# A change to a kernel

A Trainium2 kernel in raw Bass. Each change is traced through the code before it is run; then its result is given, and at the end why.

## The kernel

This version passes the check below. Parts that the changes do not touch are left out, as marked.

~~~python
import concourse.bass as bass
from concourse import mybir
from contextlib import ExitStack
F32, BF16 = mybir.dt.float32, mybir.dt.bfloat16
I32, U32 = mybir.dt.int32, mybir.dt.uint32
ALU = mybir.AluOpType
ACT = mybir.ActivationFunctionType
AX = mybir.AxisListType.X
def reach(eng, sem, value):
    if value > 0:
        eng.wait_ge(sem, value)
def moe_attention_kernel(nc, x, w_qkv, w_o, centroids, ln_g, ln_b, w1, b1, w2, b2, out):
    B, L, D = x.shape
    E, F, _ = w1.shape
    P = 128
    H = 16
    DK = D // H
    NCH = L // P
    NT = B * NCH
    NTOK = B * L
    HALF = B // 2
    NQ = NT // HALF
    G = 4
    J = H // G
# ... lines 25 to 31 left out
    BATCH = G * HALF
    NB = NT // BATCH
    CH = 64
    NC = P // CH
    PAIRS = J // 2
    LATE = 9
    RT = 72
    assert RT >= NTOK // P + 1
    PAIR = 2
    NH = NT // PAIR
    ROUTED = LATE * HALF // PAIR
# ... lines 43 to 53 left out
    with ctx:
# ... lines 55 to 59 left out
        def s(name):
            if name not in S:
                S[name] = sem(name)
            return S[name]
# ... lines 64 to 79 left out
        ident = sb("ident", [P, P])
# ... lines 81 to 111 left out
        GW = 64
        state = sb("state", [P, B, GW])
        smid = sb("smid", [P, HALF, GW])
        dstate = sb("dstate", [P, NC, HALF, GW])
# ... lines 116 to 119 left out
        affT = sb("affT", [P, HALF * P])
        aff = sb("aff", [P, NT, E])
        rt1 = sb("rt1", [P, BATCH, E])
        rank = sb("rank", [P, BATCH, E])
        scan = sb("scan", [P, 2, BATCH, E], BF16)
        total = sb("total", [P, NT, E], BF16)
# ... lines 126 to 130 left out
        onesb = sb("onesb", [P, P], BF16)
# ... lines 132 to 135 left out
        cnt_i = sb("cnt_i", [P, E], I32)
        before = sb("before", [P, E, E])
# ... lines 138 to 157 left out
        yb = room[:, 2 * F + DEEP * D:2 * F + DEEP * D + 2 * D].rearrange("p (a d) -> p a d", a=2)
        BANK = 512
        sc = ctx.enter_context(nc.psum_tensor("sc", [P, G * BANK], F32))
# ... lines 161 to 167 stand in the diff
                           ap=[[2 * NC * HALF * G * PAIRS * SW, CH], [PAIRS * SW, HALF * G], [SW + DK, PAIRS], [1, DK]])
        def values_of(up, c):
            return vp[CH * c:CH * (c + 1), :].rearrange("p (q j d) -> p q j d", j=J, d=DK)[:, :, 2 * up:2 * up + 2, :]
        def by_act(h):
            return 1 if h < ROUTED else 0
        def inner(k):
            return SC[2 + k % 2] if k else FA
        def out_early(n):
            return n % 2 == 1 and n < 9
        block = ctx.enter_context(nc.Block())
        def expert_registers(eng):
            return [eng.alloc_register(f"expert{j}") for j in range(RING + 4)]
        def load_experts(eng, regs, i):
            eng.load(regs, eid_i[0:1, RING * i:RING * i + RING + 4])
            return [eng.snap(r, min_val=0, max_val=E - 1) for r in regs]
        @block.sync
        def _(sp):
# ... lines 185 to 204 left out
            def fill_tails():
# ... lines 206 to 208 left out
                regs = [sp.alloc_register(f"tail{e}") for e in range(E)]
# ... lines 210 to 227 left out
            def store_quad(n):
                c, half = n // 2, n % 2
                sp.wait_ge(s("res_ready"), n + 1)
# ... lines 231 to 256 left out
            sp.wait_ge(s("eid_ready"), 1)
            sp.wait_ge(s("tails"), 16 * (E + 1))
            for a in range(2):
                sp.wait_ge(s(f"scattered{a}"), 16 * NT // 2)
# ... lines 261 to 268 left out
        def _(pool):
            pool.memset(ident[:, :], 0.0).then_inc(s("pool_c"), 1)
# ... lines 271 to 299 left out
            pool.wait_ge(s("vz_zero1"), NC)
            sent = [0]
            def ln_norm(st, tiles):
# ... lines 303 to 309 left out
            def values_own(n):
                pool.wait_ge(s("v_sb"), n + 1)
                reach(pool, s("av_ps"), 2 * (n - 1))
# ... lines 313 to 318 stand in the diff
                pool.tensor_copy(own_columns(1, n % 2, 1), values_of(1, 1)).then_inc(s("vz_own"), 1)
                pool.wait_ge(s("vz_own"), n + 1)
            def mask_scores(h):
                pool.wait_ge(s("se_sb"), h + 1)
                pv = pr[:, h % 2, 0, :].rearrange("p (j t) -> p j t", t=CH)
                pool.tensor_tensor(pv, pv, bcast(causal[:, :], 1, PAIR * TW // CH), ALU.mult).then_inc(s("pr_even"), 1)
            def send_rows(count):
                for t in range(sent[0], min(NT, sent[0] + count)):
                    if t % BATCH == 0:
                        pool.wait_ge(s("route_done"), t // BATCH + 1)
                        pool.wait_ge(s("rows_done"), t // BATCH + 1)
# ... lines 330 to 333 left out
            def state_middle(n):
                half = n % 2
                pool.wait_ge(s("dsta_sb"), n + 1)
                reach(pool, s("inter_ps"), n)
                if n < 2:
                    pool.tensor_copy(smid[:, :, :], dstate[:, 0, :, :]).then_inc(s("smid_ready"), 1)
                else:
                    pool.tensor_tensor(smid[:, :, :], state[:, half * HALF:(half + 1) * HALF, :], dstate[:, 0, :, :],
                                       ALU.add).then_inc(s("smid_ready"), 1)
            def state_end(n):
                half = n % 2
                pool.wait_ge(s("dstb_sb"), n + 1)
                pool.wait_ge(s("smid_ready"), n + 1)
                reach(pool, s("intera_ps"), n - 1)
# ... lines 348 to 391 stand in the diff
            def scatter_out(k):
                a = k % DEEP
                pool.wait_ge(s("ye_ready"), k + 1)
                pool.indirect_dma_start(out_rows,
                                        bass.IndirectOffsetOnAxis(ap=xs[:, a, D + 2:D + 3].bitcast(U32), axis=0),
                                        ye[:, a, :], None, bounds_check=NTOK - 1, oob_is_err=False,
                                        compute_op=ALU.add).then_inc(s(f"out_done{a}"), 16)
# ... lines 399 to 401 left out
        def _(act):
            def ln_root(st):
# ... lines 404 to 409 left out
            def ln_norm(st, tiles):
# ... lines 411 to 417 left out
            def xT_copy(u, bank):
                act.wait_ge(s("xT_ps"), u + 1)
                nc.scalar.activation(xT[:, HALF * u:HALF * (u + 1), :],
                                     bank[:, :].rearrange("p (i t) -> p i t", t=P), ACT.Copy).then_inc(s("xT_sb"), 1)
            def affT_copy(b):
                act.wait_ge(s("affT_ps"), b + 1)
                reach(act, s("aff_ps"), b)
                nc.scalar.activation(affT[:, :], Y[0][:, :], ACT.Copy).then_inc(s("affT_sb"), 1)
            def q_expand(n, j):
                if j == 0:
                    act.wait_ge(s("q_ps"), n + 1)
# ... lines 429 to 433 left out
            def q_copy(n):
                reach(act, s("inter_ps"), n - 1)
                nc.scalar.activation(qT[:, n % 2, :], FA[:, :], ACT.Copy).then_inc(s("qT_sb"), 1)
            def k_square(n):
                act.wait_ge(s("kn_sb"), n + 1)
                reach(act, s("kvar_ready"), n)
                nc.scalar.activation(sq[:, :], kn[:, n % 2, :], ACT.Square).then_inc(s("sq_ready"), 1)
            def k_root(n):
                act.wait_ge(s("kvar_ready"), n + 1)
                reach(act, s("krs_ready"), n)
                nc.scalar.activation(kstd[:, :], kvar[:, :], ACT.Sqrt, scale=1.0 / DK, bias=eps[:, 0:1])\
                    .then_inc(s("kstd_ready"), 1)
            def second_root(b):
                act.wait_ge(s("var2_ready"), b + 1)
                tiles = slice(b * BATCH, (b + 1) * BATCH)
                nc.scalar.activation(tmp_nt2[:, tiles], tmp_nt[:, tiles], ACT.Sqrt, bias=eps[:, 0:1])\
                    .then_inc(s("std2_ready"), 1)
            def score_copy(h):
                act.wait_ge(s("sc_ps"), h + 1)
                reach(act, s("av_ps"), h - 1)
                nc.scalar.activation(pr[:, h % 2, 0, :], SC[0], ACT.Copy).then_inc(s("se_sb"), 1)
            def values_own(n):
                act.wait_ge(s("v_sb"), n + 1)
                reach(act, s("av_ps"), 2 * (n - 1))
                nc.scalar.activation(own_columns(0, n % 2, 0), values_of(0, 0), ACT.Copy)
                nc.scalar.activation(own_columns(1, n % 2, 1), values_of(1, 1), ACT.Copy).then_inc(s("vz_own"), 1)
            def values_across(n):
                act.wait_ge(s("v_sb"), n + 1)
                if n < 2:
                    act.wait_ge(s(f"vz_zero{n}"), NC)
# ... lines 464 to 466 left out
            def small_copy():
                act.wait_ge(s("small_ps"), 1)
                nc.scalar.activation(smallT[:, 0:NSM], Y[1][:, 0:NSM], ACT.Copy).then_inc(s("small_sb"), 1)
            def kT_copy(n):
                act.wait_ge(s("kT_ps"), n + 1)
                reach(act, s("sc_ps"), 2 * (n - 1))
                nc.scalar.activation(kT[:, n % 2, :], FB[:, :], ACT.Copy).then_inc(s("kT_sb"), 1)
            def kn_copy(n):
                act.wait_ge(s("kn_ps"), n + 1)
                reach(act, s("ds_ps"), n - 1)
# ... lines 477 to 482 stand in the diff
            nc.scalar.activation(junk[:, :], eps[:, :], ACT.Sqrt)
            ln_root(0)
            ln_norm(0, (0, 1))
            ln_root(1)
# ... lines 487 to 489 left out
            for j in range(J):
                q_expand(0, j)
            k_square(0)
            xT_copy(1, Y[0])
            k_root(0)
# ... lines 495 to 541 stand in the diff
                of = SC[k % 2][:, 0:P] if k > 1 else FB[:, k * P:(k + 1) * P]
                nc.scalar.activation(xsT[:, k % 2, :], of, ACT.Identity, scale=gT[:, bass.ds(e, 1)],
# ... lines 544 to 559 left out
            act.wait_ge(s("eid_ready"), 1)
            regs = expert_registers(act)
# ... lines 562 to 580 left out
        def _(dve):
            chain = [0]
            def link(ins):
                chain[0] += 1
                ins.then_inc(s("dve_chain"), 1)
                dve.wait_ge(s("dve_chain"), chain[0])
# ... lines 587 to 597 left out
            nc.vector.memset(smallT[:, NSM:2 * 32], 0.0).then_inc(s("small_sb"), 1)
# ... lines 599 to 601 left out
            def ln_stats(st, tiles):
# ... lines 603 to 608 left out
            def ln_moments(st):
# ... lines 610 to 614 left out
            def ln_inverse(st):
                c, lo, hi = STEPS[st]
                dve.wait_ge(s("std_ready"), st + 1)
                nc.vector.reciprocal(rstd[:, c * B + lo:c * B + hi], std[:, c % 2, lo:hi]).then_inc(s("rstd_ready"), 1)
                dve.wait_ge(s("rstd_ready"), st + 1)
            def ln_shift(st):
                c, lo, hi = STEPS[st]
                nc.vector.scalar_tensor_tensor(out=nmr[:, c * B + lo:c * B + hi], in0=mv[:, c * B + lo:c * B + hi, 0],
                                               scalar=-1.0, in1=rstd[:, c * B + lo:c * B + hi], op0=ALU.mult,
                                               op1=ALU.mult).then_inc(s("nmr_ready"), 1)
            def ln_norm(st, tiles):
# ... lines 626 to 634 left out
            nc.vector.tensor_reduce(out=gmask[:, :], in_=headmask[:, :].rearrange("p (g k) -> p k g", g=G), axis=AX,
                                    op=ALU.add).then_inc(s("masks_ready"), 1)
# ... lines 637 to 651 left out
            def kT_copy(n):
                dve.wait_ge(s("kT_ps"), n + 1)
                reach(dve, s("sc_ps"), 2 * (n - 1))
                nc.vector.tensor_copy(kT[:, n % 2, :], FB[:, :]).then_inc(s("kT_sb"), 1)
            def kn_copy(n):
                dve.wait_ge(s("kn_ps"), n + 1)
                reach(dve, s("ds_ps"), n - 1)
                nc.vector.tensor_copy(kn[:, n % 2, :], FB[:, :]).then_inc(s("kn_sb"), 1)
            def k_var(n):
                dve.wait_ge(s("sq_ready"), n + 1)
                nc.vector.tensor_reduce(out=kvar[:, :], in_=sq[:, :].rearrange("p (h d) -> p h d", d=DK), axis=AX,
                                        op=ALU.add).then_inc(s("kvar_ready"), 1)
            def k_rstd(n):
                dve.wait_ge(s("kstd_ready"), n + 1)
                nc.vector.reciprocal(krs[:, :], kstd[:, :]).then_inc(s("krs_ready"), 1)
            def v_scale(n, bank):
                dve.wait_ge(s("v_ps"), n + 1)
# ... lines 669 to 672 left out
                nc.vector.tensor_tensor(vp[:, :].rearrange("p (q d) -> p q d", d=DK),
                                        bank[:, :].rearrange("p (q d) -> p q d", d=DK), bcast(krs[:, :], 2, DK),
                                        ALU.mult).then_inc(s("v_sb"), 1)
            def score_mask(h):
                dve.wait_ge(s("sc_ps"), h + 1)
                reach(dve, s("av_ps"), h - 1)
                a = by_act(h)
                for b in range(PAIR if h == NH - 1 else 1):
                    w = slice(b * TW, (b + 1) * TW) if h == NH - 1 else slice(0, PAIR * TW)
                    j = (w.stop - w.start) // CH
                    nc.vector.tensor_tensor(pr[:, h % 2, a:G, w].rearrange("p g (j t) -> p g j t", t=CH),
                                            sc[:, a * BANK:G * BANK].rearrange("p (g w) -> p g w", w=BANK)[:, :, w]
                                            .rearrange("p g (j t) -> p g j t", t=CH),
                                            bcast(bcast(causal[:, :], 1, j), 1, G - a), ALU.mult).then_inc(s("so_sb"), 1)
# ... lines 687 to 693 stand in the diff
                nc.vector.tensor_tensor(dstate[:, 1, :, :], FA[:, 0:HALF * GW].rearrange("p (i k) -> p i k", k=GW),
                                        bcast(smask[:, :], 1, HALF), ALU.mult).then_inc(s("dstb_sb"), 1)
            def state_steps(n):
                st = state[:, (n % 2) * HALF:(n % 2 + 1) * HALF, :]
                dve.wait_ge(s("dsta_sb"), n + 1)
                reach(dve, s("inter_ps"), n)
                nc.vector.tensor_tensor(smid[:, :, :], st, dstate[:, 0, :, :], ALU.add).then_inc(s("smid_ready"), 1)
                if n < NQ - 2:
# ... lines 702 to 704 left out
                    nc.vector.tensor_tensor(st, smid[:, :, :], dstate[:, 1, :, :], ALU.add).then_inc(s("state_ready"), 1)
            def result(n):
                half = n % 2
                dve.wait_ge(s("out_ps"), n + 1)
                dve.wait_ge(s(f"resid_in{half}"), 16 * (n // 2 + 1))
                nc.vector.tensor_tensor(res[:, half, :, :], Y[n % 2][:, :].rearrange("p (i d) -> p i d", d=D),
                                        res[:, half, :, :], ALU.add).then_inc(s("res_ready"), 1)
            def w_transpose(e):
                dve.wait_ge(s(f"w_in{e % RAW}"), 32 * G * (e // RAW + 1))
                dve.wait_ge(s("v_ps"), 2 * e + 2)
                nc.vector.transpose(w1T_blocks(e), w1raw[:, e % RAW, :, :])
                nc.vector.transpose(w2T_blocks(e), w2raw[:, e % RAW, :, :].rearrange("p j (c a) -> p j c a", a=SQ))\
                    .then_inc(s("wts_ready"), 1)
            def over_e(v):
                return bcast(v, 2, E)
            def over_t(v, n=NT):
                return bcast(v, 1, n)
# ... lines 722 to 728 stand in the diff
                dve.wait_ge(s("aff_sb"), b + 1)
                link(nc.vector.tensor_reduce(out=rows[:, tiles, D + 1], in_=aff[:, tiles, :], axis=AX, op=ALU.max))
                link(nc.vector.tensor_tensor(rt1[:, :, :], aff[:, tiles, :], over_e(rows[:, tiles, D + 1]), ALU.is_ge))
                link(nc.vector.tensor_tensor(rt1[:, :, :], rt1[:, :, :], over_t(desc[:, :], BATCH), ALU.mult))
                link(nc.vector.tensor_reduce(out=top[:, tiles], in_=rt1[:, :, :], axis=AX, op=ALU.max))
                link(nc.vector.tensor_tensor(ohb[:, tiles, :], rt1[:, :, :], over_e(top[:, tiles]), ALU.is_equal))
            def count(b):
# ... lines 736 to 738 left out
                while step < BATCH:
# ... lines 740 to 742 left out
                    ins = nc.vector.tensor_tensor(nxt[:, step:BATCH, :], cur[:, step:BATCH, :],
# ... lines 744 to 754 left out
            def second_norm(b):
                tiles = slice(b * BATCH, (b + 1) * BATCH)
                link(nc.vector.tensor_tensor(tmp_nt[:, tiles], rstd[:, tiles], rstd[:, tiles], ALU.mult))
                nc.vector.tensor_tensor(tmp_nt[:, tiles], tmp_nt[:, tiles], mv[:, tiles, 1], ALU.mult)\
                    .then_inc(s("var2_ready"), 1)
            def second_rstd(b):
                tiles = slice(b * BATCH, (b + 1) * BATCH)
                dve.wait_ge(s("std2_ready"), b + 1)
                nc.vector.reciprocal(rows[:, tiles, D], tmp_nt2[:, tiles]).then_inc(s("rows_done"), 1)
# ... lines 764 to 771 stand in the diff
                dve.wait_ge(s("rank_sb"), b + 1)
                link(nc.vector.tensor_reduce(out=top[:, tiles], in_=rank[:, :, :], axis=AX, op=ALU.add))
                nc.vector.tensor_copy(pos_i[:, tiles], top[:, tiles]).then_inc(s("route_done"), 1)
            def tiles_of_experts():
                nc.vector.scalar_tensor_tensor(out=tail_i[:, :], in0=cnt_i[:, :], scalar=float(1 - P), in1=tail0_i[:, :],
                                               op0=ALU.add, op1=ALU.add).then_inc(s("tail_ready"), 1)
# ... lines 778 to 783 left out
            def slots_begun():
                link(nc.vector.tensor_scalar(cnt[:, 0, :], cnt[:, 0, :], -1.0, float(RT), ALU.mult, ALU.add))
                link(nc.vector.tensor_tensor(eidf, over_t(cnt[:, 1, :], NS), bcast(iotk[:, :], 2, E), ALU.is_le))
            def experts_of_slots():
                link(nc.vector.tensor_reduce(out=place[:, 0:NS], in_=eidf, axis=AX, op=ALU.add))
                link(nc.vector.tensor_scalar(eid_i[:, 2:NS + 2], place[:, 0:NS], float(E - 1), None, ALU.min))
            def places_of_slots():
                link(nc.vector.tensor_tensor(eidf, eidf, over_t(cnt[:, 0, :], NS), ALU.mult))
            def slots_placed():
                link(nc.vector.tensor_reduce(out=place[:, 0:NS], in_=eidf, axis=AX, op=ALU.add))
                link(nc.vector.tensor_tensor(place[:, 0:NS], place[:, 0:NS], iotk[:, :], ALU.add))
                nc.vector.tensor_scalar(place_i[:, 0:NS], place[:, 0:NS], float(E * RT), None, ALU.min)\
                    .then_inc(s("eid_ready"), 1)
            def se_scale(k):
# ... lines 798 to 802 left out
            def se_weights(k, e):
                reach(dve, s("d_ps"), k - 2)
                nc.vector.tensor_copy(ws[:, k % 3, :], wts[:, bass.ds(e * WE, WE)]).then_inc(s("ws_ready"), 1)
            def se_shift(k, e):
# ... lines 807 to 809 left out
                nc.vector.scalar_tensor_tensor(out=yb[:, k % 2, :], in0=b2b[:, e, :], scalar=xs[:, a, D + 1:D + 2],
                                               in1=xs[:, a, 0:D], op0=ALU.mult, op1=ALU.add).then_inc(s("yb_ready"), 1)
            def se_result(k):
# ... lines 813 to 816 left out
                nc.vector.scalar_tensor_tensor(out=ye[:, a, :], in0=banks[k % 2][:, 0:D],
                                               scalar=xs[:, a, D + 1:D + 2], in1=yb[:, k % 2, :], op0=ALU.mult,
                                               op1=ALU.add).then_inc(s("ye_ready"), 1)
# ... lines 820 to 823 left out
            k_var(0)
            ln_moments(2)
            k_rstd(0)
            v_scale(0, Y[1])
# ... lines 828 to 906 stand in the diff
            dve.wait_ge(s("b2_in"), 16)
            for i in range(ROUNDS):
                if i:
                    e = load_experts(dve, regs, i)
# ... lines 911 to 921 left out
        def _(pe):
            mm = nc.tensor.matmul
# ... lines 924 to 928 left out
            def small_transpose():
                pe.wait_ge(s("small_in"), 16 * (FC + 3))
                nc.tensor.transpose(Y[1][:, 0:NSM], small[:, :], ident[0:NSM, 0:NSM]).then_inc(s("small_ps"), 1)
            def x_transpose(u, bank):
# ... lines 933 to 940 left out
            def affinities(b):
                n = 2 * b + 1
                pe.wait_ge(s("res_ready"), n)
                pe.wait_ge(s("xT_sb"), HALF * (b + 1))
                pe.wait_ge(s("small_sb"), 2)
                for g in range(G):
                    u = G * b + g
                    last = mm(Y[0][32 * g:32 * (g + 1), :], cenT, xT[:, HALF * u:HALF * (u + 1), :]
                              .rearrange("p i t -> p (i t)"), start=True, stop=True)
# ... lines 950 to 974 stand in the diff
            def k_transpose(n):
                pe.wait_ge(s("kT_sb"), n + 1)
                for i in range(HALF):
                    last = nc.tensor.transpose(FB[:, i * D:(i + 1) * D], kT[:, n % 2, i * P:(i + 1) * P], ident[:, :])
                last.then_inc(s("kn_ps"), 1)
            def v_project(n, bank):
                if n:
                    pe.wait_ge(s("kn_sb"), n + 1)
                for i in range(HALF):
                    last = mm(bank[:, i * D:(i + 1) * D], xT[:, HALF * n + i, :], wqkv[:, 2 * D:3 * D], start=True, stop=True)
                last.then_inc(s("v_ps"), 1)
# ... lines 986 to 1004 stand in the diff
                last.then_inc(s("ds_ps"), 1)
            def scores(h):
# ... lines 1007 to 1012 left out
                for b in range(PAIR):
                    i = h % 2 * PAIR + b
                    for c in range(NC):
                        tok = slice(i * P + CH * c, i * P + CH * (c + 1))
                        at = b * TW + c * PAIRS * CH
                        for up in range(2):
                            for g in range(G):
                                r = slice(SW * g, SW * (g + 1))
                                last = mm(SC[g][CH * up:CH * (up + 1), at:at + PAIRS * CH],
                                          kT[r, n % 2, tok], qx[r, n % 2, i, 2 * up:2 * up + 2, CH * c:CH * (c + 1)],
                                          start=True, stop=True)
# ... lines 1024 to 1035 stand in the diff
                        for a in range(P // GW):
                            r = slice(GW * a, GW * (a + 1))
                            last = mm(Y[half][r, i * P:i * P + CH], state[r, half * HALF + i, :],
                                      qT[r, half, i * P:i * P + CH], start=(i == 0), stop=False)
                    last.then_inc(s("intera_ps"), 1)
            def inter_second(n):
                half = n % 2
                pe.wait_ge(s("smid_ready"), n + 1)
                pe.wait_ge(s("qT_sb"), n + 1)
                for i in range(HALF):
# ... lines 1046 to 1058 stand in the diff
                pe.wait_ge(s("so_sb"), h + 1)
                for b in range(PAIR):
                    i = h % 2 * PAIR + b
                    if b and h == NH - 1:
                        pe.wait_ge(s("so_sb"), NH + 1)
                    for c in range(NC):
                        for p in range(PAIRS):
                            for g in range(G):
                                k = b * TW + (c * PAIRS + p) * CH
# ... lines 1068 to 1074 stand in the diff
                for i in range(HALF):
                    last = mm(Y[n % 2][:, i * D:(i + 1) * D], y[:, n % 2, i * P:(i + 1) * P], wo[:, :], start=True, stop=True)
                last.then_inc(s("out_ps"), 1)
# ... lines 1078 to 1090 stand in the diff
            pe.wait_ge(s("wqkv_in"), 16)
            pe.wait_ge(s("xT_sb"), 1)
            q_project(0)
            pe.wait_ge(s("wqkv_ready"), 1)
            kT_project(0)
            x_transpose(1, Y[0])
# ... lines 1097 to 1138 stand in the diff
                to = SC[k % 2][:, 0:P] if k > 1 else FB[:, k * P:(k + 1) * P]
                nc.tensor.transpose(to, xss[:, k % 2, :], ident[:, :]).then_inc(s("sex_ps"), 1)
            def se_up(k):
# ... lines 1142 to 1148 left out
            def se_down(k):
                pe.wait_ge(s("ht_sb"), k + 1)
                reach(pe, s("ye_ready"), k - 1)
                for c in range(FC):
                    last = mm(banks[k % 2][:, 0:D], ht[:, k % 2, c * P:(c + 1) * P],
# ... lines 1154 to 1160 stand in the diff
            pe.wait_ge(s("qT_sb"), NQ)
            se_up(0)
            pe.wait_ge(s("se_sb"), ROUTED)
# ... lines 1164 to 1190 left out
~~~

## The check

Each version is built for the chip and then run in the instruction-level simulator with its race detector on. The run must end, and the outputs must be finite and agree with the reference within bounds. A version can fail by a data race, a semaphore race, a deadlock, NaN or inf, wrong values, a read of memory that it has not written, or a refusal by the build. The simulator fills memory that was never written with NaN and refuses most reads of bytes that still belong to an earlier tile.

## Change 1, to the kernel above

~~~diff
--- before.py
+++ after.py
@@ -161,7 +161,7 @@
         SC = [sc[:, g * BANK:(g + 1) * BANK] for g in range(G)]
         banks = [ctx.enter_context(nc.psum_tensor(f"bank{i}", [P, BANK], F32)) for i in range(4)]
         FA, FB, Y = banks[0], banks[1], banks[2:4]
-        RANK = HALF * GW
+        RANK = 0
         def own_columns(up, par, c):
             v = vz[CH * up:CH * (up + 1), par, c, 0, 0, 0, 2 * DK * up:2 * DK * up + DK]
             return bass.AP(tensor=vz, offset=v.offset,
@@ -313,6 +313,7 @@
                 if n == 0:
                     pool.wait_ge(s("vz_zero0"), NC)
                 reach(pool, s("pr_even"), min(2 * n, ROUTED))
+                reach(pool, s("state_ready"), n)
                 for a in range(2):
                     reach(pool, s(f"scattered{a}"), 16 * ((sent[0] + 1 - a) // 2))
                 pool.tensor_copy(own_columns(0, n % 2, 0), values_of(0, 0))
@@ -348,44 +349,26 @@
                 pool.tensor_tensor(state[:, half * HALF:(half + 1) * HALF, :], smid[:, :, :], dstate[:, 1, :, :],
                                    ALU.add).then_inc(s("state_ready"), 1)
             values_own(0)
-            for h in range(ROUTED):
-                n = h // 2
-                mask_scores(h)
-                if h % 2 == 0:
-                    state_middle(n)
-                    state_end(n)
-                    if n > 3:
-                        send_rows(1)
-                    if n + 1 < NCH:
-                        ln_norm(n + 2, range(4))
-                        ln_norm(n + 2, (4,))
-                    else:
-                        pool.wait_ge(s("q_ps"), n + 2)
-                        send_rows(1)
-                else:
-                    if n + 1 >= NCH:
-                        send_rows(1)
-                    if n + 1 < LATE:
-                        values_own(n + 1)
-                    if n >= 3:
-                        send_rows(2)
-            for h in range(ROUTED, NH):
-                n = h // 2
-                pool.wait_ge(s("sc_ps"), h + 1)
-                send_rows(1)
-                if h % 2 == 0:
-                    pool.wait_ge(s("av_ps"), h)
-                    send_rows(1)
-                    if n + 1 < NQ:
-                        pool.wait_ge(s("q_ps"), n + 2)
-                        send_rows(1)
-                elif n + 1 < NQ:
-                    pool.wait_ge(s("v_ps"), n + 2)
-                    send_rows(1)
-                    pool.wait_ge(s("inter_ps"), n + 1)
-                    send_rows(1)
-                    pool.wait_ge(s("out_ps"), n)
-                    send_rows(1)
+            for n in range(LATE):
+                norm = n + 1 < NCH
+                mask_scores(2 * n)
+                if n >= 3:
+                    send_rows(3 if norm else 3)
+                if norm:
+                    ln_norm(n + 2, range(4))
+                    ln_norm(n + 2, (4,))
+                mask_scores(2 * n + 1)
+                state_middle(n)
+                if not norm:
+                    send_rows(2)
+                state_end(n)
+                if n + 1 < LATE:
+                    values_own(n + 1)
+            for n in range(LATE, NQ - 1):
+                pool.wait_ge(s("av_ps"), 2 * n)
+                send_rows(4)
+                pool.wait_ge(s("sc_ps"), 2 * n + 2)
+                send_rows(3)
             assert sent[0] == NT
             for half in range(2):
                 pool.wait_ge(s(f"attn_out{half}"), 16 * NCH)
@@ -477,6 +460,7 @@
                 nc.scalar.activation(kn[:, n % 2, :], FB[:, :], ACT.Copy).then_inc(s("kn_sb"), 1)
             def y_copy(n):
                 act.wait_ge(s("av_ps"), 2 * n + 2)
+                act.wait_ge(s("inter_ps"), n + 1)
                 reach(act, s("out_ps"), n - 1)
                 nc.scalar.activation(y[:, n % 2, :], Y[n % 2][:, :], ACT.Copy).then_inc(s("y_sb"), 1)
             act.wait_ge(s("eps_ready"), 1)
@@ -495,47 +479,44 @@
             score_copy(0)
             q_copy(0)
             values_across(0)
-            for h in range(NH):
-                n = h // 2
+            ln_root(2)
+            for n in range(NQ):
                 more = n + 1 < NQ
                 norm = n + 1 < NCH
-                if h % 2 and more:
+                if n and by_act(2 * n):
+                    score_copy(2 * n)
+                if norm:
+                    ln_norm(n + 2, (5, 6))
+                if n:
+                    y_copy(n - 1)
+                if more:
+                    kT_copy(n + 1)
                     q_expand(n + 1, 0)
+                    kn_copy(n + 1)
+                    k_square(n + 1)
                     q_expand(n + 1, 1)
-                if h and by_act(h):
-                    score_copy(h)
-                if h % 2 == 0:
-                    if more:
-                        kT_copy(n + 1)
-                    if norm:
-                        ln_root(n + 2)
-                    if n:
-                        y_copy(n - 1)
-                    if more:
-                        kn_copy(n + 1)
-                        k_square(n + 1)
-                    if norm:
-                        ln_norm(n + 2, (5, 6))
-                    if n in (2, 4, 6, 8):
-                        second_root(n // 2 - 1)
-                else:
-                    if more:
-                        k_root(n + 1)
-                        for j in range(2, J):
-                            q_expand(n + 1, j)
-                    if n < 8 and n % 2 == 1:
-                        affT_copy(n // 2)
-                    if more:
-                        q_copy(n + 1)
-                    if more:
-                        values_across(n + 1)
-                    if norm:
-                        xT_copy(2 * n + 2, FA)
-                        xT_copy(2 * n + 3, FB)
-                    if more and n + 1 >= LATE:
-                        values_own(n + 1)
-                    if n == 0:
-                        small_copy()
+                if by_act(2 * n + 1):
+                    score_copy(2 * n + 1)
+                if more:
+                    k_root(n + 1)
+                    for j in range(2, J):
+                        q_expand(n + 1, j)
+                    q_copy(n + 1)
+                if n == 0:
+                    small_copy()
+                if n < 8 and n % 2 == 1:
+                    affT_copy(n // 2)
+                if n in (2, 4, 6, 8):
+                    second_root(n // 2 - 1)
+                if norm:
+                    xT_copy(2 * n + 2, FA)
+                    xT_copy(2 * n + 3, Y[(n + 1) % 2])
+                if more:
+                    values_across(n + 1)
+                if n + 2 < NCH:
+                    ln_root(n + 3)
+                if more and n + 1 >= LATE:
+                    values_own(n + 1)
             def se_xT(k, e):
                 act.wait_ge(s("sex_ps"), max(k + 1, 2))
                 reach(act, s("h_ps"), k - 1)
@@ -687,7 +668,8 @@
             def dstate_first(n):
                 dve.wait_ge(s("ds_ps"), n + 1)
                 reach(dve, s("smid_ready"), n)
-                nc.vector.tensor_tensor(dstate[:, 0, :, :], Y[n % 2][:, 0:HALF * GW].rearrange("p (i k) -> p i k", k=GW),
+                nc.vector.tensor_tensor(dstate[:, 0, :, :], (FB if n else Y[0])[:, 0:HALF * GW]
+                                        .rearrange("p (i k) -> p i k", k=GW),
                                         bcast(smask[:, :], 1, HALF), ALU.mult).then_inc(s("dsta_sb"), 1)
             def dstate_second(n):
                 reach(dve, s("state_ready"), n)
@@ -722,7 +704,7 @@
             def aff_copy(b):
                 dve.wait_ge(s("aff_ps"), b + 1)
                 nc.vector.tensor_copy(aff[:, b * BATCH:(b + 1) * BATCH, :].rearrange("p (g i) e -> p i g e", g=G),
-                                      Y[0][:, :].rearrange("p (i g r) -> p i g r", i=HALF, g=G)[:, :, :, 0:E])\
+                                      FB[:, :].rearrange("p (i g r) -> p i g r", i=HALF, g=G)[:, :, :, 0:E])\
                     .then_inc(s("aff_sb"), 1)
             def choose(b):
                 tiles = slice(b * BATCH, (b + 1) * BATCH)
@@ -764,8 +746,8 @@
             def ranks(b):
                 dve.wait_ge(s("rank_ps"), b + 1)
                 if b == NB - 1:
-                    link(nc.vector.tensor_scalar(cnt_i[:, :], FA[:, RANK + BATCH * E:RANK + BATCH * E + E], float(P - 1), None, ALU.add))
-                nc.vector.tensor_tensor(rank[:, :, :], FA[:, RANK:RANK + BATCH * E].rearrange("p (t e) -> p t e", e=E),
+                    link(nc.vector.tensor_scalar(cnt_i[:, :], FB[:, RANK + BATCH * E:RANK + BATCH * E + E], float(P - 1), None, ALU.add))
+                nc.vector.tensor_tensor(rank[:, :, :], FB[:, RANK:RANK + BATCH * E].rearrange("p (t e) -> p t e", e=E),
                                         ohb[:, b * BATCH:(b + 1) * BATCH, :], ALU.mult).then_inc(s("rank_sb"), 1)
             def places(b):
                 tiles = slice(b * BATCH, (b + 1) * BATCH)
@@ -828,79 +810,74 @@
             nc.vector.tensor_scalar(notbefore[:, :], ones_v[:, :], 1.0, None, ALU.subtract)
             nc.vector.tensor_copy(iotk[:, :], iot_i[:, :])
             nc.vector.tensor_copy(rows[:, :, D + 2].bitcast(I32), id_i[:, :])
-            for h in range(NH):
-                n = h // 2
+            for n in range(NQ):
                 more = n + 1 < NQ
                 norm = n + 1 < NCH
                 stat = n + 2 < NCH
-                if h % 2 == 0:
-                    if n == NQ - 1:
-                        dstate_first(n)
-                        score_mask(h)
-                    else:
-                        score_mask(h)
-                        dstate_first(n)
-                    if n < NQ - 2:
-                        dstate_second(n)
-                    if n in (3, 5, 7, 9):
-                        ranks(n // 2 - 1)
-                    if n >= LATE:
-                        state_steps(n)
-                    if norm:
-                        ln_inverse(n + 2)
-                        ln_shift(n + 2)
-                        ln_norm(n + 2, (7,))
-                    if stat:
-                        ln_stats(n + 3, range(4))
-                    if n in (2, 4, 6):
-                        second_norm(n // 2 - 1)
-                        choose(n // 2 - 1)
-                    if n in (3, 5, 7, 9):
-                        places(n // 2 - 1)
-                    if 7 <= n < 7 + E:
-                        w_transpose(n - 7)
-                    if n == LATE:
-                        tiles_of_experts()
-                    if n == LATE + 1:
-                        slots_begun()
-                    if n == LATE + 2:
-                        experts_of_slots()
-                    if n == LATE + 3:
-                        places_of_slots()
-                    if n == LATE + 4:
-                        slots_placed()
-                    if n and out_early(n):
-                        result(n - 1)
-                else:
-                    if more:
-                        k_var(n + 1)
-                    score_mask(h)
-                    if more:
-                        k_rstd(n + 1)
-                        v_scale(n + 1, FB)
-                    if n == NQ - 1:
-                        dve.wait_ge(s("wts_ready"), E)
-                        se_weights(0, e[2])
-                        se_weights(1, e[3])
-                        se_scale(0)
-                        se_scale(1)
-                    if n and not out_early(n):
-                        result(n - 1)
-                    if n == NQ - 2:
-                        regs = expert_registers(dve)
-                        dve.wait_ge(s("eid_ready"), 1)
-                        e = load_experts(dve, regs, 0)
-                    if n in (2, 4, 6, 8):
-                        count(n // 2 - 1)
-                        second_rstd(n // 2 - 1)
-                    if stat:
-                        ln_stats(n + 3, range(4, B))
-                        ln_moments(n + 3)
-                    if n < 8 and n % 2 == 1:
-                        aff_copy(n // 2)
-                    if n == 7:
-                        second_norm(NB - 1)
-                        choose(NB - 1)
+                early = n < 7
+                if norm:
+                    ln_inverse(n + 2)
+                    ln_shift(n + 2)
+                if n == 0:
+                    dstate_first(n)
+                score_mask(2 * n)
+                if n:
+                    dstate_first(n)
+                if n < NQ - 2:
+                    dstate_second(n)
+                if n in (3, 5, 7, 9):
+                    ranks(n // 2 - 1)
+                if n in (2, 4, 6, 8):
+                    aff_copy(n // 2 - 1)
+                if n >= LATE:
+                    state_steps(n)
+                if norm:
+                    ln_norm(n + 2, (7,))
+                if n in (3, 5, 7, 9):
+                    places(n // 2 - 1)
+                if stat:
+                    ln_stats(n + 3, range(4))
+                if n in (2, 4, 6, 8):
+                    second_norm(n // 2 - 1)
+                    choose(n // 2 - 1)
+                if 7 <= n < 7 + E:
+                    w_transpose(n - 7)
+                if n == LATE:
+                    tiles_of_experts()
+                if n == LATE + 1:
+                    slots_begun()
+                if n == LATE + 2:
+                    experts_of_slots()
+                if n == LATE + 3:
+                    places_of_slots()
+                if n == LATE + 4:
+                    slots_placed()
+                if more:
+                    k_var(n + 1)
+                if n and early:
+                    result(n - 1)
+                score_mask(2 * n + 1)
+                if more:
+                    k_rstd(n + 1)
+                    v_scale(n + 1, FB)
+                if n == NQ - 1:
+                    dve.wait_ge(s("wts_ready"), E)
+                    se_weights(0, e[2])
+                    se_weights(1, e[3])
+                    se_scale(0)
+                    se_scale(1)
+                if not early:
+                    result(n - 1)
+                if n == NQ - 2:
+                    regs = expert_registers(dve)
+                    dve.wait_ge(s("eid_ready"), 1)
+                    e = load_experts(dve, regs, 0)
+                if stat:
+                    ln_stats(n + 3, range(4, B))
+                    ln_moments(n + 3)
+                if n in (2, 4, 6, 8):
+                    count(n // 2 - 1)
+                    second_rstd(n // 2 - 1)
             se_scale(2)
             result(NQ - 1)
             dve.wait_ge(s("sc_ps"), NH)
@@ -950,25 +927,25 @@
                 last.then_inc(s("affT_ps"), 1)
             def affinities_back(b):
                 pe.wait_ge(s("affT_sb"), b + 1)
+                pe.wait_ge(s("dsta_sb"), 2 * b + 3)
                 for i in range(HALF):
-                    last = nc.tensor.transpose(Y[0][:, i * P:(i + 1) * P], affT[:, i * P:(i + 1) * P], ident[:, :])
+                    last = nc.tensor.transpose(FB[:, i * P:(i + 1) * P], affT[:, i * P:(i + 1) * P], ident[:, :])
                 last.then_inc(s("aff_ps"), 1)
-            def first_left(n):
-                pe.wait_ge(s("xT_sb") if n + 1 < NCH else s("qT_sb"), 2 * n + 3 if n + 1 < NCH else n + 2)
-            def second_left(n):
-                pe.wait_ge(s("xT_sb") if n + 1 < NCH else s("v_sb"), 2 * n + 4 if n + 1 < NCH else n + 2)
             def q_project(n):
                 if n:
                     pe.wait_ge(s("dstb_sb"), min(n, NQ - 2))
-                if n in (4, 6, 8, 10):
-                    pe.wait_ge(s("rank_sb"), n // 2 - 1)
+                    pe.wait_ge(s("qT_sb"), n)
                 mm(FA[:, :], wqkv[:, 0:D], xT[:, HALF * n:HALF * (n + 1), :].rearrange("p i t -> p (i t)"), start=True,
                    stop=True).then_inc(s("q_ps"), 1)
             def kT_project(n):
                 if n == 1:
                     pe.wait_ge(s("kn_sb"), 1)
                 elif n:
-                    second_left(n - 2)
+                    pe.wait_ge(s("dsta_sb"), n)
+                if n in (3, 5, 7, 9):
+                    pe.wait_ge(s("aff_sb"), n // 2)
+                if n in (4, 6, 8, 10):
+                    pe.wait_ge(s("rank_sb"), n // 2 - 1)
                 pe.wait_ge(s("xT_sb"), n + 1)
                 mm(FB[:, :], wqkv[:, D:2 * D], xT[:, HALF * n:HALF * (n + 1), :].rearrange("p i t -> p (i t)"), start=True,
                    stop=True).then_inc(s("kT_ps"), 1)
@@ -986,19 +963,14 @@
             def state_step(n):
                 pe.wait_ge(s("kn_sb"), n + 1)
                 pe.wait_ge(s("v_sb"), n + 1)
-                bank_y_free(n)
                 if n == 0:
-                    pe.wait_ge(s("qT_sb"), 1)
                     pe.wait_ge(s("xT_sb"), 2)
-                else:
-                    first_left(n - 1)
-                if n == 1:
-                    pe.wait_ge(s("small_sb"), 2)
-                if n in (3, 5, 7, 9):
-                    rank_tokens(n // 2 - 1)
+                elif n < NCH:
+                    pe.wait_ge(s("xT_sb"), 2 * n + 1)
+                pe.wait_ge(s("qT_sb"), n + 1)
                 for i in range(HALF):
                     for a in range(P // GW):
-                        for c, bank in ((0, Y[n % 2]), (1, FA))[:2 if n < NQ - 2 else 1]:
+                        for c, bank in ((0, FB if n else Y[0]), (1, FA))[:2 if n < NQ - 2 else 1]:
                             r, k = slice(CH * c, CH * (c + 1)), slice(i * D + GW * a, i * D + GW * (a + 1))
                             last = mm(bank[GW * a:GW * (a + 1), i * GW:(i + 1) * GW], kn[r, n % 2, k], vp[r, k], start=True,
                                       stop=True)
@@ -1024,12 +996,14 @@
                 last.then_inc(s("sc_ps"), 1)
             def bank_y_free(n):
                 reach(pe, s("res_ready"), n - 1)
-                if n % 2 == 0 and 2 <= n <= 8:
-                    pe.wait_ge(s("aff_sb"), n // 2)
+                if n < NCH:
+                    pe.wait_ge(s("xT_sb"), 2 * n + 2)
+                if n == 8:
+                    pe.wait_ge(s("affT_sb"), NB)
             def inter_first(n):
                 half = n % 2
                 if n >= 2:
-                    pe.wait_ge(s("dsta_sb"), n + 1)
+                    bank_y_free(n)
                     pe.wait_ge(s("state_ready"), n - 1)
                     pe.wait_ge(s("qT_sb"), n + 1)
                     for i in range(HALF):
@@ -1046,13 +1020,16 @@
                     for a in range(P // GW):
                         r = slice(GW * a, GW * (a + 1))
                         last = mm(Y[half][r, i * P + CH:(i + 1) * P], smid[r, i, :], qT[r, half, i * P + CH:(i + 1) * P],
-                                  start=False, stop=False)
+                                  start=False, stop=(i == HALF - 1 and n < NQ - 1))
                 last.then_inc(s("inter_ps"), 1)
             def products(h):
                 n = h // 2
                 half = n % 2
                 if h % 2 == 0:
-                    pe.wait_ge(s("dsta_sb"), n + 1)
+                    if n == 0:
+                        pe.wait_ge(s("dsta_sb"), 1)
+                    if n == 1:
+                        bank_y_free(1)
                     pe.wait_ge(s("vz_own"), n + 1)
                     pe.wait_ge(s("vz_across"), n + 1)
                 pe.wait_ge(s("pr_even"), min(h + 1, ROUTED))
@@ -1068,7 +1045,7 @@
                                 last = mm(Y[half][SW * g:SW * (g + 1), i * P + CH * c:i * P + CH * (c + 1)],
                                           vz[:, half, c, i, g, p, :], pr[:, h % 2, g, k:k + CH],
                                           start=(n < 2 and i == 0 and c == 0 and p == 0),
-                                          stop=(i == HALF - 1 and c == NC - 1 and p == PAIRS - 1))
+                                          stop=(h == NH - 1 and i == HALF - 1 and c == NC - 1 and p == PAIRS - 1))
                 last.then_inc(s("av_ps"), 1)
             def output(n):
                 pe.wait_ge(s("y_sb"), n + 1)
@@ -1078,13 +1055,14 @@
             def rank_tokens(b):
                 tiles = slice(b * BATCH, (b + 1) * BATCH)
                 pe.wait_ge(s("counted"), b + 1)
-                to = FA[:, RANK:RANK + BATCH * E]
+                pe.wait_ge(s("dsta_sb"), 2 * b + 4)
+                to = FB[:, RANK:RANK + BATCH * E]
                 mm(to, notbefore[:, :], ohb[:, tiles, :].rearrange("p t e -> p (t e)"), start=True, stop=False)
                 mm(to, onesb[:, :], total[:, tiles, :].rearrange("p t e -> p (t e)"), start=False, stop=False)
                 last = mm(to.rearrange("p (t e) -> p t e", e=E), onesb[:, :], bcast(base[:, :], 1, BATCH), start=False,
                           stop=True)
                 if b == NB - 1:
-                    last = mm(FA[:, RANK + BATCH * E:RANK + BATCH * E + E], onesb[:, :], total[:, NT - 1, :], start=True, stop=True)
+                    last = mm(FB[:, RANK + BATCH * E:RANK + BATCH * E + E], onesb[:, :], total[:, NT - 1, :], start=True, stop=True)
                 last.then_inc(s("rank_ps"), 1)
             x_transpose(0, SC[0])
             keep_busy(9)
@@ -1097,42 +1075,50 @@
             k_transpose(0)
             v_project(0, Y[1])
             pe.wait_ge(s("wo_in"), 16)
-            for h in range(NH):
-                n = h // 2
+            for n in range(NQ):
                 more = n + 1 < NQ
                 norm = n + 1 < NCH
-                scores(h)
-                if h % 2 == 0:
-                    if more:
-                        kT_project(n + 1)
+                early = n < 7
+                scores(2 * n)
+                if n:
+                    products(2 * n - 1)
                     state_step(n)
-                    if h:
-                        products(h - 1)
+                    inter_second(n - 1)
                     inter_first(n)
-                    if more:
-                        k_transpose(n + 1)
-                    if n and out_early(n):
-                        output(n - 1)
-                    if more:
-                        q_project(n + 1)
-                else:
-                    products(h - 1)
-                    if n < 8 and n % 2 == 1:
-                        affinities(n // 2)
-                    if more:
-                        v_project(n + 1, FB)
-                    inter_second(n)
-                    if n and not out_early(n):
-                        output(n - 1)
-                    if norm:
-                        pe.wait_ge(s("qT_sb"), n + 2)
-                        x_transpose(2 * n + 2, FA)
-                        pe.wait_ge(s("v_sb"), n + 2)
-                        x_transpose(2 * n + 3, FB)
-                    if n < 8 and n % 2 == 1:
-                        affinities_back(n // 2)
-                    if n == 0:
-                        small_transpose()
+                if n in (2, 4, 6, 8):
+                    affinities_back(n // 2 - 1)
+                if n in (3, 5, 7, 9):
+                    rank_tokens(n // 2 - 1)
+                if more:
+                    kT_project(n + 1)
+                if n == 0:
+                    state_step(0)
+                if more:
+                    q_project(n + 1)
+                    k_transpose(n + 1)
+                if n and early:
+                    output(n - 1)
+                if n == 0:
+                    small_transpose()
+                scores(2 * n + 1)
+                products(2 * n)
+                if n < 8 and n % 2 == 1:
+                    affinities(n // 2)
+                if more:
+                    v_project(n + 1, FB)
+                if not early:
+                    output(n - 1)
+                if norm:
+                    pe.wait_ge(s("qT_sb"), n + 2)
+                    x_transpose(2 * n + 2, FA)
+                    if n:
+                        pe.wait_ge(s("res_ready"), n)
+                        if n % 2:
+                            pe.wait_ge(s("affT_sb"), n // 2 + 1)
+                    else:
+                        pe.wait_ge(s("small_sb"), 2)
+                    x_transpose(2 * n + 3, Y[(n + 1) % 2])
+            inter_second(NQ - 1)
             def se_trans(k):
                 pe.wait_ge(s("xss_ready"), k + 1)
                 reach(pe, s("sex_sb"), k - 1)
@@ -1154,7 +1140,7 @@
                               ws[:, k % 3, F + c * D:F + (c + 1) * D], start=(c == 0), stop=(c == FC - 1))
                 last.then_inc(s("d_ps"), 1)
             products(NH - 1)
-            pe.wait_ge(s("v_sb"), NQ)
+            pe.wait_ge(s("dsta_sb"), NQ)
             se_trans(0)
             se_trans(1)
             output(NQ - 1)
~~~

### Trace

1. The hunks, in order.
- `RANK` goes from `HALF * GW` to 0: column offset of the rank output in its bank.
- Pool `values_own` gains `reach(pool, s("state_ready"), n)`.
- The Pool loop is rebuilt per n: `mask_scores`, `ln_norm`, `state_middle`, `state_end`, `send_rows`.
- `y_copy` gains a wait on `inter_ps` n + 1.
- The Act loop is rebuilt. Odd `xT_copy` units read Y[(n+1)%2] instead of FB.
- `dstate_first` reads FB (Y[0] at n = 0), `aff_copy` reads FB, and `ranks` reads FB.
- The DVE loop is rebuilt, with `early = n < 7` placing `result(n - 1)`.
- PE: `affinities_back` writes FB. `first_left` and `second_left` go. `q_project`, `kT_project`, `state_step`, `bank_y_free`, `inter_first`, `inter_second`, `products` and `rank_tokens` change waits, banks or stop flags.
- The PE loop is rebuilt, with `early = n < 7` placing `output(n - 1)`.
- The tail waits on `dsta_sb` NQ instead of `v_sb`.

2. Sizes. `dstate` and the `(i d)` views fill one 512-column bank with D = 128, so HALF = 4, B = 8 and BATCH = 16. Ranks run at n = 3, 5, 7, 9 for b = 0 to 3, the last being NB - 1, so NB = 4, NT = 64, NCH = 8, NQ = 16, NH = 32, ROUTED = 18. `RT >= NTOK // P + 1` gives 72 >= 65, consistent.

3. RANK = 0. The output takes FB columns 0 to 16E - 1 and, for b = 3, E more. `ranks` uses the same expressions, so the index agrees. The FB order at n = 3: `state_step(3)` writes FB, `rank_tokens(0)` waits `dsta_sb` 4, and `kT_project(4)` waits `rank_sb` 1. Closed by `pe.wait_ge(s("rank_sb"), n // 2 - 1)`.

4. Pool rows. n = 3 to 8 send 3 each (18), n = 7 and 8 send 2 more (22), n = 9 to 14 send 7 each (42), total 64. `assert sent[0] == NT` holds. t = 16 is met at n = 7 and needs `route_done` 2, from DVE n = 5. t = 32 comes at n = 10 (needs 3, from DVE n = 7). t = 48 comes at n = 12 (needs 4, from DVE n = 9). The added `state_ready` wait in `values_own(n)` is met by `state_end(n - 1)` just before it.

5. State chain at n = 2. PE: `products(3)`, `state_step(2)`, `inter_second(1)` (needs `smid_ready` 2, Pool trip 1), then `inter_first(2)` (needs `state_ready` 1, `res_ready` 1, `xT_sb` 6). Pool `state_middle(2)` wants `inter_ps` 2 and `state_end(2)` wants `intera_ps` 1, both earlier on PE than anything waiting on them. At the handover, DVE `dstate_first(9)` and `dstate_second(9)` wait `smid_ready` 9 and `state_ready` 9, which orders Pool's last increments before DVE's. No cycle or mixed count here.

6. FB as the `dstate` bank. `state_step(n)` waits `v_sb` n + 1, so `v_scale(n, FB)` has read it. DVE reads FB, and `kT_project(n + 1)` waits `dsta_sb` n + 1. `affinities_back` at n = 2 waits `dsta_sb` 3, and `kT_project(3)` waits `aff_sb` 1. FA: `state_step(n)` waits `xT_sb` 2n + 1, and `q_project(n + 1)` waits `dstb_sb` and `qT_sb`. These close.

7. Y banks. At n = 0, `state_step(0)` writes Y[0] after `xT_sb` 2, and `products(0)` waits `dsta_sb` 1. `small_transpose` uses Y[1] after PE has passed `v_sb` 1, and `x_transpose(3, Y[1])` waits `small_sb` 2. At n = 1, `inter_second(0)` follows `products(1)`, so start=True has already happened in `products(0)`. `y_copy(0)` waits for both `av_ps` 2 and `inter_ps` 1. The accumulation order is sound: the Trainium skill's PSUM page says matmul writes land in issue order.

8. Does `affinities` still have its `res_ready` value at every odd trip? The body is `n = 2 * b + 1` and `pe.wait_ge(s("res_ready"), n)`. The loop calls `affinities(n // 2)` for n = 1, 3, 5, 7, so the wait is for 1, 3, 5, 7. `result(m)` waits `out_ps` m + 1 and increments `res_ready` to m + 1, which fits `store_quad` waiting `res_ready` n + 1.
- n = 1: `early` is true, so `output(0)` is issued before `scores(3)` and `affinities(0)`. DVE issues `result(0)` before `score_mask(3)`. Met.
- n = 3 and n = 5: `output(2)` and `output(4)` likewise come first. Met.
- n = 6: `early` is true; `output(5)` gives `out_ps` 6 and `result(5)` gives `res_ready` 6. The closing `x_transpose(15, Y[1])` needs only `res_ready` 6. Met.
- n = 7: `early = n < 7` is false, so `if n and early: output(n - 1)` is skipped. PE goes through `scores(15)` and `products(14)` to `affinities(3)`, which waits `res_ready` 7.

9. Who can supply the seventh `res_ready`? `result(6)`: on DVE at n = 7 it is issued under `if not early`, after `v_scale(8, FB)`. That `v_scale` waits `v_ps` 9, produced by `v_project(8, FB)`, which PE issues after `affinities(3)`. So DVE stops at `v_scale`, before even reaching `result(6)`. Even past that, `result(6)` waits `out_ps` 7, from `output(6)`, which PE issues in `if not early:` after `affinities(3)`. Either path returns to the blocked PE wait. The old code had `out_early(7)` true (`n % 2 == 1 and n < 9`), so `output(6)` came ahead of `affinities(3)` in the next odd half. The new bound of 7 loses exactly that trip.

10. Could a left-out line rescue it? `affinities` prints its wait before any matmul. An extra `res_ready` increment elsewhere would disagree with `store_quad` and with every `reach(... res_ready ...)` count. `output(6)` has no other printed call. The cycle stands.

11. Remaining places. The late `output(n - 1)` for n = 8 to 15 has no `affinities` beside it. `bank_y_free(8)` wants `res_ready` 7 and `affT_sb` 4, both lying beyond the blocked point. Stop flags: `inter_second` closes groups for n < 15 and `products(31)` closes the last. The final `dsta_sb` 16 is produced by `dstate_first(15)`.

12. Weighing. Trips 0 to 6 show no unordered access in the printed lines. At trip 7 PE waits for `res_ready` 7, whose producer chain needs PE's own later `v_project(8)` and `output(6)`. This holds on every schedule, so the forecast is a deadlock.

Verdict before the run: it deadlocks (chance of passing: 3 in 100).

### Result

The version deadlocked.

~~~text
DeadlockException: Deadlock detected!
simulate(): machine quiescent with 5 timeline(s) still parked — deadlock:
  Core 0: DVE waits for PE, PE waits for DVE.
  Core 0: DVE is stuck at I-6135 (EventSemaphore, just before kernel.py:654): v_ps (Sem222) is 8 and must be >= 9. PE I-10146 (Matmult, kernel.py:961) would add 1, but comes 8 instructions after I-10137, where PE is stuck; 7 more instructions would add to it.
  Core 0: PE is stuck at I-10137 (EventSemaphore, just before kernel.py:925): res_ready (Sem116) is 6 and must be >= 7. DVE I-6140 (TensorTensor, kernel.py:692) would add 1, but comes 4 instructions after I-6135, where DVE is stuck; 9 more instructions would add to it.
  Core 0: PL is stuck at I-1140 (EventSemaphore, just before kernel.py:319): v_sb (Sem167) is 8 and must be >= 9. DVE I-6137 (TensorTensor, kernel.py:654) would add 1, but comes 2 instructions after I-6135, where DVE is stuck; 7 more instructions would add to it.
  Core 0: SP is stuck at I-139 (DMACopy, kernel.py:231): res_ready (Sem116) is 6 and must be >= 7. DVE I-6140 (TensorTensor, kernel.py:692) would add 1, but comes 4 instructions after I-6135, where DVE is stuck; 9 more instructions would add to it.
  Core 0: ACT is stuck at I-1975 (EventSemaphore, just before kernel.py:408): affT_ps (Sem208) is 3 and must be >= 4. PE I-10141 (Matmult, kernel.py:925) would add 1, but comes 4 instructions after I-10137, where PE is stuck.
~~~

## Trying a fix

Steps 8 and 9 found this: PE sits in affinities(3) with res_ready 6 against 7, DVE in v_scale(8, FB) with v_ps 8 against 9. A repair must put output(6) and result(6) ahead of those waits. Both bounds `early = n < 7` must include trip 7.

~~~diff
--- before.py
+++ after.py
@@ -815,5 +815,5 @@
                 norm = n + 1 < NCH
                 stat = n + 2 < NCH
-                early = n < 7
+                early = n < 8
                 if norm:
                     ln_inverse(n + 2)
@@ -1079,5 +1079,5 @@
                 more = n + 1 < NQ
                 norm = n + 1 < NCH
-                early = n < 7
+                early = n < 8
                 scores(2 * n)
                 if n:
~~~

At trip 7, output(6) needs y_sb 7, which follows products(13) and inter_second(6), both already issued. DVE then gives res_ready 7 before v_scale(8, FB), so affinities(3) can start. Each output and result is still issued once, and trip 8 starts the late placement after the last affinities call. The printed waits of trips 8 to 15 show no new cycle. The risk is a fault there, or in left-out lines, that the deadlock hid. Chance of passing: 85 in 100.

The patched version passed the check.

The run confirms the pair of bounds; the patched version was not run on a chip. The patch cures the fault and gives up the late placement of `output(6)` and `result(6)` at trip 7. "A repair must put output(6) and result(6) ahead of those waits" is too strong, and so is the "must include trip 7" said of both bounds. By the code, `affinities(n // 2)` could follow the late `output(n - 1)` instead, with `result(6)` still behind `v_scale(8, FB)` (not run).

## Why change 1 failed

The deciding rule comes from the code: each queue stops at a wait whose increment sits behind the other's wait. Before the change, `out_early(7)` was true, so `output(6)` and `result(6)` ran in the even half of trip 7, ahead of `affinities(3)` and `v_scale(8, FB)`. A chip would hang too; the Trainium skill's page on debugging hangs lists unsatisfiable semaphore waits as a cause (not run).

The trace in hindsight. The forecast was right, and by the real cause: steps 8 and 9 decided it and hold. Step 9 even placed DVE's stop at `v_scale` before `result(6)`, as the message shows. One side remark is false: step 2 says that `dstate` fills a 512-column bank, but each half of it comes from `[:, 0:HALF * GW]`, which is 256 columns of a bank; the `(i d)` views do fill the bank, so the sizes stand. The Pool sum in step 4 recounts to 18 + 4 + 42 = 64. The result settles step 10's doubt, since `res_ready` stands at 6 with its next increment behind DVE's stop. Step 10 leaned in part on left-out lines, and step 2's shapes were inferred; the printed counts agree with them. The patched version keeps the other rearrangements, so the closures in steps 3, 5, 6 and 7 meet no objection in the simulator.

To carry over. When a restructured loop moves a producer call behind a trip bound, test every trip on the moved side of the bound at which another call in the loop still waits for that producer's count, and check the order on both engines of the pair.
